# A change to a kernel

A Trainium2 kernel in Tile for eight cores. Each change is traced through the code before it is run; then its result is given, and at the end why.

## The inputs

From the reference program:

~~~python
kernel_name = 'mk_seq_postln_d1_jaxref_r4_4be0c8'
_drawn_inputs = setup_float32
def setup_float32(seed: int=0):
    np.random.seed(seed)
    _w = jnp.asarray
    def _L0_attn_setup():
        import jax, jax.numpy as jnp
        import numpy as np
        D_MODEL = 256
        NHEAD = 16
        WIN = 128
        key = jax.random.key(0)
        k0, k1, k2 = jax.random.split(key, 3)
        B, S = (4, 1024)
        x = jax.random.normal(k0, (B, S, D_MODEL), dtype=jnp.float32)
        Wqkv = jax.random.normal(k1, (D_MODEL, 3 * D_MODEL), dtype=jnp.float32) * 0.02
        bqkv = jnp.zeros((3 * D_MODEL,), dtype=jnp.float32)
        Wout = jax.random.normal(k2, (D_MODEL, D_MODEL), dtype=jnp.float32) * 0.02
        bout = jnp.zeros((D_MODEL,), dtype=jnp.float32)
        return {'x': x, 'Wqkv': Wqkv, 'bqkv': bqkv, 'Wout': Wout, 'bout': bout}
    _L0_attn_in = _L0_attn_setup()
    def _L0_ffn_setup():
        import jax, jax.numpy as jnp
        import numpy as np
        EPS = 1e-05
        def _quantize(W):
            gamma = jnp.mean(jnp.abs(W))
            return jnp.clip(jnp.round(W / (gamma + EPS)), -1.0, 1.0)
        key = jax.random.key(0)
        k_x, k_w1, k_b1, k_w2, k_b2 = jax.random.split(key, 5)
        n_embd = 256
        d_ff = 4 * n_embd
        B, S = (4, 1024)
        bound1 = 1.0 / np.sqrt(n_embd)
        bound2 = 1.0 / np.sqrt(d_ff)
        x = jax.random.normal(k_x, (B, S, n_embd), dtype=jnp.float32)
        W1 = jax.random.uniform(k_w1, (d_ff, n_embd), jnp.float32, -bound1, bound1)
        b1 = jax.random.uniform(k_b1, (d_ff,), jnp.float32, -bound1, bound1)
        W2 = jax.random.uniform(k_w2, (n_embd, d_ff), jnp.float32, -bound2, bound2)
        b2 = jax.random.uniform(k_b2, (n_embd,), jnp.float32, -bound2, bound2)
        return {'x': x, 'W1': W1, 'b1': b1, 'W2': W2, 'b2': b2}
    _L0_ffn_in = _L0_ffn_setup()
    _d = {'L0_attn_x': _L0_attn_in['x'], 'L0_attn_Wqkv': _L0_attn_in['Wqkv'], 'L0_attn_bqkv': _L0_attn_in['bqkv'], 'L0_attn_Wout': _L0_attn_in['Wout'], 'L0_attn_bout': _L0_attn_in['bout'], 'L0_ffn_W1': _L0_ffn_in['W1'], 'L0_ffn_b1': _L0_ffn_in['b1'], 'L0_ffn_W2': _L0_ffn_in['W2'], 'L0_ffn_b2': _L0_ffn_in['b2']}
    _x0 = _d['L0_attn_x']
    _d['L0_attn_x'] = jax.random.normal(jax.random.fold_in(jax.random.key(0), 1), (16, 512, 256), dtype=_x0.dtype)
    del _x0
    return _d
def setup_float32(seed=0):
    import zlib
    import numpy as np
    out = dict(_drawn_inputs(seed))
    spreads = {'L0_attn_bqkv': (0.0, 0.1), 'L0_attn_bout': (0.0, 0.1)}
    factors = {'L0_attn_Wqkv': 8.0, 'L0_ffn_b1': 21.92, 'L0_ffn_b2': 64.0}
    for name, (base, spread) in spreads.items():
        noise = np.random.default_rng([zlib.crc32(name.encode()), seed]).standard_normal(out[name].shape)
        drawn = base * np.exp(spread * noise) if base else spread * noise
        out[name] = jnp.asarray(drawn.astype(out[name].dtype))
    for name, factor in factors.items():
        out[name] = (out[name] * factor).astype(out[name].dtype)
    return out
def setup_inputs():
    return {k: jnp.asarray(v).astype(jnp.bfloat16) for k, v in setup_float32(0).items()}
~~~

## The kernel

This version passes the check below. Parts that the changes do not touch are left out, as marked.

~~~python
import heapq
from contextlib import ExitStack
from concourse import mybir
from concourse.libnrt import (
    PhysicalAddress,
    get_dma_mask_from_physical,
    logical_to_physical_core_id,
)
from concourse.masks import make_identity
ET = mybir.EngineType
ACT = mybir.ActivationFunctionType
OP = mybir.AluOpType
BF = mybir.dt.bfloat16
F32 = mybir.dt.float32
CORES = ("core_a", "core_b", "hbm")
SCALE = 1.0 / 16.0
LN_EPS = 1e-5
Q_EPS = 1e-5
def input_shard_spec():
    return {
        "L0_attn_x": (CORES, None, None),
        "L0_ffn_W1": (CORES, None),
        "L0_ffn_W2": (None, CORES),
    }
PE, AC, DV, PO = "pe", "act", "dve", "pool"
LAT = 180
TICK, WARM_COLS = 3413.0, 3060
T0 = 8650.0
class Bank:
    def __init__(self, tag, n=1):
        self.tag, self.n, self.users, self.left = tag, n, 0, 0
        self.tile = None
class Task:
    __slots__ = ("eng", "cost", "fn", "deps", "prio", "banks", "seq", "start", "end", "left",
                 "outs", "ready", "done_lat", "slots", "mode", "dens")
class Plan:
    def __init__(self, banks):
        self.tasks, self.free, self.count = [], dict(banks), {}
        self.filler = None
        self.base = 0.0
    def add(self, eng, cost, fn, deps=(), prio=None, banks=(), lat=LAT, slots=0, mode=None, dens=1.0):
        k = Task()
        k.eng = eng if isinstance(eng, tuple) else (eng,)
        k.cost = cost if isinstance(cost, dict) else {e: cost for e in k.eng}
        k.fn, k.seq = fn, len(self.tasks)
        k.deps = [d for d in deps if d is not None]
        k.prio = (self.base if prio is None else prio, k.seq)
        k.banks = list(banks) if isinstance(banks, (list, tuple)) else [banks]
        k.slots, k.mode, k.dens = slots, mode, dens
        for b in k.banks:
            b.users += 1
            b.left += 1
        k.outs, k.left, k.ready, k.done_lat = [], len(k.deps), 0.0, lat
        for d in k.deps:
            d.outs.append(k)
        self.tasks.append(k)
        return k
    def clock(self, tick):
        if self.count.get(tick - 1, 0) < WARM_COLS:
            return 1.2
        return 1.95 if self.count.get(tick - 2, 0) >= WARM_COLS else 2.4
    def pe_time(self, k, t, cols):
        if k.mode != self.mode:
            t += 256 / self.clock(int((t + T0) // TICK))
# ... lines 65 to 77 left out
    def wants_filler(self, t):
        tick = int((t + T0) // TICK)
        have, left = self.count.get(tick, 0), (tick + 1) * TICK - T0 - t
        if t < 550 or self.free["misc"] < 2:
            return False
        return t < 2700 or have < 3300 and have + left * self.clock(tick) * 0.9 > WARM_COLS
    def run(self):
        t, busy = 0.0, {}
        self.mode, self.slot, self.block = None, 80, -3000.0
        ready = [k for k in self.tasks if k.left == 0]
        events, order, held = [], [], set()
        remaining = len(self.tasks)
        while remaining:
# ... lines 91 to 126 left out
            while events and events[0][0] <= t:
                _, kind, _, k, e = heapq.heappop(events)
                if kind == 0:
                    remaining -= 1
                    for o in k.outs:
                        o.ready = max(o.ready, t + (k.done_lat if e not in o.eng else 60))
                        o.left -= 1
# ... lines 134 to 138 left out
                elif kind == 1:
                    for b in k.banks:
                        b.left -= 1
                        if b.left == 0:
                            self.free[b.tag] += b.n
        print('PLAN', t + T0)
        for k, e in order:
            k.fn(e)
def row(ap):
    return ap.rearrange("(o n) -> o n", o=1)
class Kernel:
    def __init__(self, tc, ins, outs, es):
        self.tc, self.nc, self.ins, self.out = tc, tc.nc, ins, outs[0]
        self.es = es
        self.const = es.enter_context(tc.sbuf_pool(name="const", bufs=1))
        self.big = es.enter_context(tc.sbuf_pool(name="big", bufs=1))
        self.work = es.enter_context(tc.sbuf_pool(name="work", bufs=2))
        self.psc = es.enter_context(tc.psum_pool(name="psc", bufs=2))
        self.pm = es.enter_context(tc.psum_pool(name="pm", bufs=4))
        self.plan = Plan({"sc": 2, "misc": 4})
    def misc(self, shape, dt, name):
        return self.pm.tile(shape, dt, name=name, tag="misc")
    def load(self):
        nc, ins, c, b = self.nc, self.ins, self.const, self.big
        x = ins["L0_attn_x"][:, :, :].rearrange("b (n p) d -> p b n d", p=128)
        wqkv = ins["L0_attn_Wqkv"][:, :].rearrange("(k p) n -> p k n", p=128)
        self.x = [b.tile([128, 4, 256], BF, name=f"x{i}") for i in range(2)]
        self.wqkv = c.tile([128, 2, 768], BF, name="wqkv")
        self.brow = c.tile([1, 512 + 1024], BF, name="brow")
        nc.sync.dma_start(out=self.x[0][:], in_=x[:, 0])
        nc.scalar.dma_start(out=self.wqkv[:, :, 0:512], in_=wqkv[:, :, 0:512])
        nc.scalar.dma_start(out=self.brow[:, 0:512], in_=row(ins["L0_attn_bqkv"][0:512]))
        nc.scalar.dma_start(out=self.brow[:, 512:1536], in_=row(ins["L0_ffn_b1"][:]))
        self.w1s = c.tile([128, 256], BF, name="w1s")
        self.w2s = c.tile([128, 2, 128], BF, name="w2s")
        nc.sync.dma_start(out=self.w1s[:], in_=ins["L0_ffn_W1"][:, :])
        nc.sync.dma_start(
            out=self.w2s[:], in_=ins["L0_ffn_W2"][:, :].rearrange("(o p) f -> p o f", p=128)
        )
        nc.sync.dma_start(out=self.wqkv[:, :, 512:768], in_=wqkv[:, :, 512:768])
        nc.sync.dma_start(out=self.x[1][:], in_=x[:, 1])
        self.bvb = c.tile([128, 256], BF, name="bvb")
        self.boutb = c.tile([128, 256], BF, name="boutb")
        self.b2b = c.tile([128, 256], BF, name="b2b")
        nc.sync.dma_start(
            out=self.bvb[:], in_=row(ins["L0_attn_bqkv"][512:768]).to_broadcast([128, 256])
        )
        nc.sync.dma_start(
            out=self.boutb[:], in_=row(ins["L0_attn_bout"][:]).to_broadcast([128, 256])
        )
        self.wout = c.tile([128, 2, 256], BF, name="wout")
        nc.sync.dma_start(
            out=self.wout[:],
            in_=ins["L0_attn_Wout"][:, :].rearrange("(k p) n -> p k n", p=128),
        )
        nc.sync.dma_start(out=self.b2b[:], in_=row(ins["L0_ffn_b2"][:]).to_broadcast([128, 256]))
        nc.scalar.preload_act_table_set("natural_log_exp_and_others")
    def warm(self):
        nc = self.nc
        w = self.const.tile([128, 512], BF, name="warm")
        nc.vector.memset(w[:], 0.0)
        def filler(_):
            ps = self.misc([128, 256], F32, "ps_w")
            nc.tensor.matmul(ps[:], lhsT=w[:, 0:128], rhs=w[:, 0:256], start=True, stop=True)
        self.plan.filler = filler
    def consts(self):
        nc, c = self.nc, self.const
        I32 = mybir.dt.int32
        self.one = c.tile([1, 1], BF, name="one")
        nc.vector.memset(self.one[:], 1.0)
        self.ident = c.tile([128, 128], BF, name="ident")
        make_identity(nc, self.ident[:])
        ci = c.tile([128, 64], I32, name="ci")
        pi = c.tile([128, 1], I32, name="pi")
        nc.gpsimd.iota(ci[:], pattern=[[1, 64]], base=0, channel_multiplier=0)
        nc.gpsimd.iota(pi[:], pattern=[[0, 1]], base=0, channel_multiplier=1)
        p2 = c.tile([128, 2], I32, name="p2")
        nc.vector.tensor_scalar(p2[:, 0:1], pi[:], 63, None, op0=OP.bitwise_and)
        nc.vector.tensor_scalar(p2[:, 1:2], pi[:], 16, None, op0=OP.bitwise_and)
        cf = c.tile([128, 64], F32, name="cf")
        nc.vector.tensor_copy(cf[:], ci[:])
        iu = c.tile([128, 1], F32, name="iu")
        nc.vector.tensor_copy(iu[:], p2[:, 0:1])
        self.par = c.tile([128, 2], F32, name="par")
        nc.vector.tensor_scalar(self.par[:, 1:2], p2[:, 1:2], 1.0 / 16.0, None, op0=OP.mult)
        nc.vector.tensor_scalar(
            self.par[:, 0:1], self.par[:, 1:2], -1.0, 1.0, op0=OP.mult, op1=OP.add
        )
        self.masks = c.tile([128, 320], BF, name="masks")
        m = self.masks
        nc.vector.memset(m[:], 1.0)
        lo, hi = slice(0, 64), slice(64, 128)
        for r, cs, op in ((lo, 0, OP.is_le), (lo, 64, OP.is_ge), (hi, 64, OP.is_le),
                          (hi, 128, OP.is_ge), (lo, 192, OP.is_le), (hi, 256, OP.is_ge)):
            nc.vector.tensor_scalar(
                m[r, cs : cs + 64], cf[r, :], iu[r, 0:1], None, op0=op
            )
        self.onz = c.tile([128, 3, 48], BF, name="onz")
        nc.vector.memset(self.onz[:], 1.0)
        nc.vector.memset(self.onz[:, :, 16:32], 0.0)
        nc.vector.memset(self.onz[64:128, 1, :], 0.0)
        nc.vector.memset(self.onz[0:64, 2, :], 0.0)
        self.ones_f = c.tile([128, 128], F32, name="ones_f")
        nc.gpsimd.memset(self.ones_f[:], 1.0)
        self.epsc = c.tile([128, 1], F32, name="epsc")
        nc.vector.memset(self.epsc[:], LN_EPS)
        self.mhalf = c.tile([128, 1], F32, name="mhalf")
        nc.vector.memset(self.mhalf[:], -0.5)
    def v_tiles(self, b, eng):
        nc, p = self.nc, self.big
        vz = [p.tile([128, 8, 48], BF, name=f"vz{b}{i}") for i in range(4)]
        vlo = [None] + [p.tile([128, 8, 48], BF, name=f"vl{b}{i}") for i in range(1, 4)]
        vhi = [p.tile([128, 8, 48], BF, name=f"vh{b}{i}") for i in range(3)]
        for i in range(4):
            eng.memset(vz[i][:, :, 16:32], 0.0)
            if i > 0:
                eng.memset(vlo[i][64:128, :, :], 0.0)
            if i < 3:
                eng.memset(vhi[i][0:64, :, :], 0.0)
        kp = [p.tile([128, 3, 192], BF, name=f"kp{b}{t}") for t in range(2)]
        for t in range(2):
            nc.vector.memset(kp[t][:, :, 64:128], 0.0)
        return dict(b=b, kp=kp, vz=vz, vlo=vlo, vhi=vhi, p=[[None, None], [None, None]], oT=[None, None])
    def evac(self, e):
        return {PE: self.nc.tensor, AC: self.nc.scalar, DV: self.nc.vector, PO: self.nc.gpsimd}[e]
    def bias_cols(self, d, name, lo, hi, dep):
        nc, add = self.nc, self.plan.add
        bk = Bank("misc")
        t = self.const.tile([128, hi - lo], F32, name=name)
        def mm(_):
            bk.tile = self.misc([128, hi - lo], F32, "ps_b")
            for i in range(lo, hi):
                nc.tensor.matmul(
                    bk.tile[:, i - lo : i - lo + 1], lhsT=self.brow[0:1, 128 * i : 128 * i + 128],
                    rhs=self.one[0:1, 0:1], start=True, stop=True,
                )
        k = add(PE, 32 * (hi - lo), mm, [d[dep]], banks=bk, slots=2 * (hi - lo))
        return t, add(DV, 90, lambda _: nc.vector.tensor_copy(t[:], bk.tile[:]), [k], banks=bk)
    def quantize(self, cc, d):
        nc, c, add = self.nc, self.const, self.plan.add
        part = c.tile([128, 2], F32, name="part")
        tot = c.tile([128, 2], F32, name="tot")
        thr = c.tile([128, 2, 2], F32, name="thr")
        wq = c.tile([128, 2, 256], BF, name="wq")
        wn = c.tile([128, 2, 256], BF, name="wn")
        wsh = c.tile([128, 512], BF, name="wsh")
# ... lines 285 to 292 left out
        def bc1(_):
            cc.remote_dma_broadcast_einops(
                self.allsum[:], part[:], remote_sem=cc.sems[0], repeat="R p f -> S p R f"
            )
            cc.wait_inc(cc.sems[0], 16, acquire=[self.allsum[:]])
        def total(_):
            nc.vector.tensor_reduce(
                tot[:], self.allsum[:].rearrange("p r f -> p f r"),
                axis=mybir.AxisListType.X, op=OP.add,
            )
        def bsum(_):
            b1.tile = self.misc([128, 2], F32, "ps_t")
            nc.tensor.matmul(b1.tile[:], lhsT=self.ones_f[:], rhs=tot[:], start=True, stop=True)
# ... lines 306 to 324 left out
        def ev(_):
            nc.vector.tensor_copy(wsh[:], b2.tile[:])
        def bc2(_):
            cc.remote_dma_broadcast_einops(
                self.wall[:], wsh[:], remote_sem=cc.sems[1], repeat="R p f -> S p R f"
            )
            cc.wait_inc(cc.sems[1], 16, acquire=[self.wall[:]])
        k = add(AC, 640, sums, [d["ws"]])
        k = add(PO, 100, bc1, [k], lat=4000)
# ... lines 334 to 338 left out
        return add(PO, 100, bc2, [k], lat=5000)
    def transpose_x(self, st, d):
        nc, b, add = self.nc, st["b"], self.plan.add
        xT = self.big.tile([128, 2, 512], BF, name=f"xT{b}")
# ... lines 343 to 354 left out
            def ev(e, k=k, bk=bk):
                (nc.vector.tensor_copy if e == DV else nc.scalar.copy)(xT[:, k, :], bk.tile[:])
# ... lines 357 to 360 left out
    def project_qk(self, st, t, d):
        nc, b, p, add = self.nc, st["b"], self.big, self.plan.add
        kT = p.tile([128, 512], BF, name=f"kT{b}{t}")
        qT = p.tile([128, 2, 512], BF, name=f"qT{b}{t}")
        st["kT"][t], st["qT"][t] = kT, qT
        deps = []
        for which in (0, 1):
            bk = Bank("misc")
            def mm(_, which=which, bk=bk):
                bk.tile = self.misc([128, 512], F32, "ps_qk")
                o = 256 * which + 128 * t
                for k in range(2):
                    nc.tensor.matmul(
                        bk.tile[:], lhsT=self.wqkv[:, k, o : o + 128], rhs=st["xT"][:, k, :],
                        start=(k == 0), stop=(k == 1),
                    )
# ... lines 377 to 388 left out
            else:
                qp = self.work.tile([128, 512], BF, name="qp")
# ... lines 391 to 399 left out
                    def msk(eng, e=e, qp=qp):
                        nc.vector.tensor_scalar(
                            qT[:, e, :], qp[:], self.par[:, e : e + 1], None, op0=OP.mult
                        )
# ... lines 404 to 414 left out
    def project_v(self, st, d):
        nc, add = self.nc, self.plan.add
        bv = self.bvb[:].rearrange("p (a e d) -> p a e d", e=2, d=16)
        out = []
        for kb in range(4):
            bk = Bank("misc")
            v = st["vz"][kb]
            def mm(_, kb=kb, bk=bk):
                bk.tile = self.misc([128, 256], F32, "ps_v")
                for k in range(2):
                    nc.tensor.matmul(
                        bk.tile[:], lhsT=st["xT"][:, k, 128 * kb : 128 * kb + 128],
                        rhs=self.wqkv[:, k, 512:768], start=(k == 0), stop=(k == 1),
                    )
# ... lines 429 to 441 left out
        st["k_v"] = out
    def mm(self, out, lhsT, rhs, start, pos):
        self.nc.tensor.matmul(
            out, lhsT=lhsT, rhs=rhs, start=start, stop=True, tile_position=pos,
            skip_group_check=True,
        )
    def masked(self, e, view, cols):
        n, w = view.shape[1], view.shape[2]
        m = self.masks[:, cols].unsqueeze(1).to_broadcast([128, n, w])
        eng = self.nc.vector if e == DV else self.nc.gpsimd
        eng.tensor_tensor(view, view, m, op=OP.mult)
    def scores(self, st, u, t, wide, prio=None):
        nc, add = self.nc, self.plan.add
        kT, qT, kp = st["kT"][t], st["qT"][t], st["kp"][t]
        if u == 0:
            segs = [[(kT[:, 128:256], 64, 192, 64), (kp[:, 0, 0:128], 0, 64, 0),
                     (kp[:, 0, 64:192], 0, 64, 192)],
                    [(kT[:, 0:128], 0, 192, 0), (kT[:, 256:384], 192, 64, 192)]]
            cols = [(slice(0, 128), slice(64, 192)), (slice(128, 256), slice(192, 320))]
        else:
            segs = [[(kT[:, 256:384], 0, 192, 256), (kp[:, 2, 0:128], 192, 64, 256),
                     (kp[:, 2, 64:192], 192, 64, 448)],
                    [(kT[:, 384:512], 64, 192, 320), (kT[:, 128:256], 0, 64, 256)]]
            cols = [(slice(128, 256), slice(0, 128)), (slice(0, 128), slice(192, 320))]
        P = self.big.tile([128, 2, 8, 256], BF, name=f"p{st['b']}{u}{t}")
        st["p"][u][t] = P
        done = [[], []]
        for xy in range(2):
            for js in ([range(4)] if wide else [range(0, 2), range(2, 4)]):
                bks = {j: Bank("sc") for j in js if j % 2 == 0}
                def q(_, js=js, xy=xy, bks=bks):
                    for bk in bks.values():
                        bk.tile = self.psc.tile([128, 2, 512], F32, name="ps_s", tag="sc")
                    for i, (src, c0, w, q0) in enumerate(segs[xy]):
                        for j in js:
                            r = slice(32 * j, 32 * j + 32)
                            o = bks[j & 2].tile[:, j & 1, :].rearrange("p (e c) -> p e c", e=2)
                            self.mm(o[:, :, c0 : c0 + w], src[r], qT[r, :, q0 : q0 + w], i == 0,
                                    (32 * j, 0))
                a = add(PE, (640, 512)[xy], q, st["k_qk"][t] + st["k_kp"][t],
                        banks=list(bks.values()), prio=prio, slots=(6, 4)[xy] * len(js),
                        mode="q", dens=1.0 if wide else 0.5)
                for j, bk in bks.items():
                    def ex(_, j=j, xy=xy, bk=bk):
                        nc.scalar.activation(
                            P[:, xy, 2 * j : 2 * j + 4, :],
                            bk.tile[:].rearrange("p s (e c) -> p (s e) c", e=2),
                            ACT.Exp, scale=SCALE,
                        )
                    def mk(e, j=j, xy=xy):
                        pc, mc = cols[xy]
                        self.masked(e, P[:, xy, 2 * j : 2 * j + 4, pc], mc)
                    k = add(AC, 905, ex, [a], banks=bk, prio=prio)
                    done[xy].append(add((DV, PO) if st["b"] and u else (PO, DV),
                                        {PO: 1110, DV: 340}, mk, [k, self.d["tri"]],
                                        prio=prio))
        st["k_p"][u][t] = done
    def edges(self, st, prio=None):
        nc, add = self.nc, self.plan.add
        E = self.big.tile([128, 4, 4, 64], BF, name=f"pe{st['b']}")
        st["edge"] = E
        st["k_e"] = []
        for jp in range(2):
            bk = Bank("sc")
            def q(_, jp=jp, bk=bk):
                bk.tile = self.psc.tile([128, 2, 512], F32, name="ps_s", tag="sc")
                for t in range(2):
                    for hi in range(2):
                        for s in range(2):
                            j = 2 * jp + s
                            r = slice(32 * j, 32 * j + 32)
                            q0 = 320 if hi else 128
                            o = bk.tile[:, s, 128 * t : 128 * t + 128]
                            self.mm(
                                o.rearrange("p (e c) -> p e c", e=2),
                                st["kp"][t][r, 1, 64 * hi : 64 * hi + 128],
                                st["qT"][t][r, :, q0 : q0 + 64], t == 0 and hi == 0, (32 * j, 0),
                            )
            def ex(_, jp=jp, bk=bk):
                nc.scalar.activation(
                    E[:, 2 * jp : 2 * jp + 2].rearrange("p j a c -> p j (a c)"),
                    bk.tile[:, :, 0:256], ACT.Exp, scale=SCALE,
                )
            def mk(e, jp=jp):
                self.masked(
                    e, E[:, 2 * jp : 2 * jp + 2].rearrange("p j a c -> p (j a) c"), slice(64, 128)
                )
            a = add(PE, 512, q, st["k_qk"][0] + st["k_qk"][1] + st["k_kp"][0] + st["k_kp"][1],
                    banks=bk, prio=prio, slots=16, mode="q", dens=0.5)
            k = add(AC, 480, ex, [a], banks=bk, prio=prio)
            st["k_e"].append(add((PO, DV), {PO: 1110, DV: 340}, mk, [k, self.d["tri"]], prio=prio))
    def attend(self, st, u, t, oT, prio_r):
        nc, add = self.nc, self.plan.add
        P, E = st["p"][u][t], st["edge"]
        vz, vlo, vhi = st["vz"], st["vlo"], st["vhi"]
        one = self.onz
        if u == 0:
            ov = [[(vz[1], 0, 64, 192, 64), (vlo[1], 0, 0, 64, 0), (vhi[0], 0, 0, 64, 192)],
                  [(vz[0], 1, 0, 192, 0), (vz[2], 1, 192, 64, 192), (vlo[2], 2, 0, 64, 128)]]
            sv = [[(0, 0, 64, 192, 64), (1, 0, 0, 64, 0), (2, 0, 0, 64, 192)],
                  [(0, 1, 0, 256, 0), (1, 2, 0, 64, 128)]]
        else:
            ov = [[(vz[2], 0, 0, 192, 0), (vlo[3], 0, 192, 64, 0), (vhi[2], 0, 192, 64, 192)],
                  [(vz[3], 1, 64, 192, 64), (vz[1], 1, 0, 64, 0), (vhi[1], 2, 0, 64, 64)]]
            sv = [[(0, 0, 0, 192, 0), (1, 0, 192, 64, 0), (2, 0, 192, 64, 192)],
                  [(0, 1, 0, 256, 0), (2, 2, 0, 64, 64)]]
        bk = Bank("misc")
        def pv(xy):
            if xy == 0:
                bk.tile = self.misc([128, 2, 256], F32, "acc")
            acc = bk.tile
            for so, parts in ((0, ov[xy]), (1, sv[xy])):
                for i, (v, src, c0, w, q0) in enumerate(parts):
                    for e in (1, 0):
                        cs = slice(0, 16) if e == 0 else slice(16, 48)
                        for j in range(4):
                            self.mm(
                                acc[32 * j : 32 * j + 16 + 16 * e, so, q0 : q0 + w],
                                v[:, 4 * t + j, cs] if so == 0 else one[:, v, cs],
                                P[:, src, 2 * j + e, c0 : c0 + w] if src < 2
                                else E[:, j, 2 * t + e, :],
                                xy == 0 and so == 0 and i == 0 and e == 1, (0, 32 * j),
                            )
        lr = self.work.tile([128, 256], F32, name="lr")
        rr = self.work.tile([128, 256], F32, name="rr")
        def ln(_):
            nc.scalar.activation(lr[:], bk.tile[:, 1, :], ACT.Ln)
            nc.scalar.activation(rr[:], lr[:], ACT.Exp, scale=-1.0)
        def mul(_):
            nc.vector.tensor_tensor(oT[:, t, :], bk.tile[:, 0, :], rr[:], op=OP.mult)
        kp = st["k_p"][u][t]
        a = add(PE, 1280, lambda _: pv(0), kp[0] + st["k_v"], banks=bk, slots=96, mode="v")
        a = add(PE, 1280, lambda _: pv(1), kp[1] + st["k_e"] + [a], banks=bk, slots=80,
                mode="v")
        a = add(AC, 700, ln, [a], banks=bk, prio=prio_r)
        return add(DV, 330, mul, [a], banks=bk)
    def attention(self, st, u, prio_r):
        oT = self.work.tile([128, 2, 256], BF, name="oT")
        st["k_o"] = [self.attend(st, u, t, oT, prio_r) for t in range(2)]
        st["oT"] = oT
    def stats(self, y, ky, fast):
        nc, w, add = self.nc, self.work, self.plan.add
        mv = w.tile([128, 2, 2], F32, name="mv")
        rs = w.tile([128, 2], F32, name="rs")
        out = []
        for i in range(2):
            def bn(_, i=i):
                stt = w.tile([128, 6], F32, name="stt")
                nc.vector.bn_stats(stt[:], y[:, i, :])
                nc.vector.bn_aggr(mv[:, i, :], stt[:])
            def rstd(e, i=i):
                if e == PO:
                    nc.gpsimd.tensor_tensor(
                        rs[:, i : i + 1], mv[:, i, 1:2], self.epsc[:], op=OP.add
                    )
                    nc.gpsimd.tensor_tensor(
                        rs[:, i : i + 1], rs[:, i : i + 1], self.mhalf[:], op=OP.pow
                    )
                else:
                    nc.scalar.activation(
                        rs[:, i : i + 1], mv[:, i, 1:2], ACT.Ln, bias=self.epsc[:]
                    )
                    nc.scalar.activation(
                        rs[:, i : i + 1], rs[:, i : i + 1], ACT.Exp, scale=-0.5
                    )
            a = add(DV, 540, bn, [ky[i]])
            out.append(add((AC,) if fast else (PO,), {PO: 800, AC: 300}, rstd, [a],
                           prio=-1 if fast else None))
        return mv, rs, out
    def post(self, st, u, d, fast, hold):
        nc, w, b, add = self.nc, self.work, st["b"], self.plan.add
        z = w.tile([128, 2, 256], BF, name="z")
        zT = w.tile([128, 2, 256], BF, name="zT")
        y = w.tile([128, 2, 256], F32, name="y")
        xb = w.tile([128, 2, 256], F32, name="xb")
        zb = w.tile([128, 2, 256], F32, name="zb")
        hT = w.tile([128, 8, 256], BF, name="hT")
        y2 = w.tile([128, 2, 256], F32, name="y2")
        o = self.big.tile([128, 2, 256], BF, name=f"o{b}{u}")
        oT = st["oT"]
        ky = []
        for i in range(2):
            bk = Bank("misc")
            def xbf(_, i=i):
                nc.gpsimd.tensor_tensor(
                    xb[:, i, :], self.x[b][:, 2 * u + i, :], self.boutb[:], op=OP.add
                )
            def mm(_, i=i, bk=bk):
                bk.tile = self.misc([128, 256], F32, "ps_o")
                for k in range(2):
                    nc.tensor.matmul(
                        bk.tile[:], lhsT=oT[:, k, 128 * i : 128 * i + 128],
                        rhs=self.wout[:, k, :], start=(k == 0), stop=(k == 1),
                    )
            def yf(_, i=i, bk=bk):
                nc.vector.tensor_tensor(y[:, i, :], bk.tile[:], xb[:, i, :], op=OP.add)
# ... lines 638 to 640 left out
        mv, rs, kr = self.stats(y, ky, fast)
        kz, kzb = [], []
        for i in range(2):
            bk = Bank("misc")
            def nrm(_, i=i, mv=mv, rs=rs):
                nc.vector.tensor_scalar(
                    z[:, i, :], y[:, i, :], mv[:, i, 0:1], rs[:, i : i + 1],
                    op0=OP.subtract, op1=OP.mult,
                )
            def zbf(_, i=i):
                nc.gpsimd.tensor_tensor(zb[:, i, :], z[:, i, :], self.b2b[:], op=OP.add)
# ... lines 652 to 657 left out
            def ev(e, i=i, bk=bk):
                dst = zT[:, :, 128 * i : 128 * i + 128]
                (nc.vector.tensor_copy if e == DV else nc.scalar.copy)(dst, bk.tile[:])
# ... lines 661 to 666 left out
        for f2 in range(4):
            bk = Bank("misc")
            def mm(_, f2=f2, bk=bk):
                bk.tile = self.misc([128, 2, 256], F32, "ps_h")
                for f1 in range(2):
                    for k in range(2):
                        nc.tensor.matmul(
                            bk.tile[:, f1, :],
                            lhsT=self.wall[:, 2 * f2 + f1, 128 * k : 128 * k + 128],
                            rhs=zT[:, k, :], start=(k == 0), stop=(k == 1),
                        )
# ... lines 678 to 690 left out
        for i in range(2):
            bk = Bank("misc")
            def mm(_, i=i, bk=bk):
                bk.tile = self.misc([128, 256], F32, "ps_f")
                for f in range(8):
                    nc.tensor.matmul(
                        bk.tile[:], lhsT=hT[:, f, 128 * i : 128 * i + 128],
                        rhs=self.wall[:, f, 256:512], start=(f == 0), stop=(f == 7),
                    )
            def yf(_, i=i, bk=bk):
                nc.vector.tensor_tensor(y2[:, i, :], bk.tile[:], zb[:, i, :], op=OP.add)
            k = add(PE, 2048, mm, kh, banks=bk, slots=16)
            ky.append(add(DV, 340, yf, [k, kzb[i]], banks=bk))
        mv, rs, kr = self.stats(y2, ky, fast)
        out = []
        for i in range(2):
            def nrm(_, i=i, mv=mv, rs=rs):
                nc.vector.tensor_scalar(
                    o[:, i, :], y2[:, i, :], mv[:, i, 0:1], rs[:, i : i + 1],
                    op0=OP.subtract, op1=OP.mult,
                )
            out.append(add(DV, 325, nrm, [kr[i]]))
        return o, out
    def ship(self, cc, ch, first, o, land):
        nc, tc = self.nc, self.tc
        sem = cc.sems[2 + ch]
        n = o.shape[1]
        ov = self.out[:, :, :].rearrange("(r b) (n p) d -> p r (b n) d", r=8, p=128)
        ov = ov[:, :, first : first + n, :]
        for arm in tc.SwitchCoreId([ET.Pool, ET.SP], n=128):
            rank = arm.logical % 8
            base = arm.logical - rank
            phys = [
                logical_to_physical_core_id(base + r, arm.node_id_4, trn_type="TRN2")
                for r in range(8)
            ]
            if rank == 0:
                if ch == 0:
                    cc.wait_entry_barrier(synchronizes=[t[:] for t in self.land])
                inc = sum(
                    bin(get_dma_mask_from_physical(phys[r], phys[0])).count("1")
                    for r in range(1, 8)
                )
                cc.wait_inc(sem, inc, acquire=[land[:]])
                nc.sync.dma_start(out=ov[:, 0], in_=o)
                for i in range(n):
                    nc.sync.dma_start(out=ov[:, 1:8, i, :], in_=land[:, :, i, :])
            else:
                pa = PhysicalAddress.from_phys(phys[0], node_id=arm.node_id_4)
                cc.remote_dma(
                    land[:, rank - 1], o, remote_sem=sem, pid=pa.pnc, routing_id=pa.rid,
                    dma_engine_mask=get_dma_mask_from_physical(phys[rank], phys[0]),
                )
    def run(self):
        tc, nc, b = self.tc, self.nc, self.big
        self.allsum = b.tile([128, 8, 2], F32, name="allsum")
        self.wall = b.tile([128, 8, 512], BF, name="wall")
        self.land = [
            b.tile([128, 7, 2 if i < 3 else 1, 256], BF, name=f"land{i}") for i in range(5)
        ]
        self.load()
        self.warm()
        self.consts()
        st = [self.v_tiles(0, nc.gpsimd), self.v_tiles(1, nc.gpsimd)]
        shared = [self.allsum[:], self.wall[:], *[t[:] for t in self.land]]
        with tc.collective(
            replica_groups=[list(range(8))], shared_outs=shared, sems=7
        ) as cc, tc.manual_schedule(engines={ET.PE, ET.Activation, ET.DVE, ET.Pool}):
            add = self.plan.add
            nop = lambda _: None
# ... lines 761 to 791 left out
            for ch in range(4):
# ... lines 793 to 799 left out
                self.attention(st[bb], u, 0)
                o, ko = self.post(st[bb], u, d, ch == 3, kos[ch - 2] if ch > 1 else [])
                kos.append(ko)
                if ch < 3:
                    add(PO, 250, lambda _, ch=ch, o=o: self.ship(
                        cc, ch, 2 * ch, o[:], self.land[ch]), ko)
                else:
                    for i in range(2):
                        add(PO, 250, lambda _, i=i, o=o: self.ship(
                            cc, 3 + i, 6 + i, o[:, i : i + 1, :], self.land[3 + i]), [ko[i]])
            self.plan.run()
def kernel(tc, ins, outs):
    with ExitStack() as es:
        es.enter_context(tc.nc.allow_low_precision(reason="bf16 operands, fp32 accumulation"))
        Kernel(tc, ins, outs, es).run()
~~~

## The check

Each version is built for the chip and then run in the instruction-level simulator with its race detector on. The run must end, and the outputs must be finite and agree with the reference within bounds. A version can fail by a data race, a semaphore race, a deadlock, NaN or inf, wrong values, a read of memory that it has not written, or a refusal by the build. The simulator fills memory that was never written with NaN and refuses most reads of bytes that still belong to an earlier tile. Tile gives a tile its slot at its first write; tiles of one tag take their slots in the order in which the code first writes them, while other ready work may be reordered; a deadlock over slots is found when the kernel is built. The race detector takes semaphore waits and drains, with what follows from them, as order. Queue order serves between TensorE's matmuls and transposes, except in the row-tile case below; on another engine it does not order a compute instruction's write after an earlier compute instruction's read, whatever the distance. It also counts as data races, when nothing orders them, two engines on one PSUM bank and 32-partition quadrant, reads included; two matmuls from different row tiles of one tiling mode into one bank and quadrant; and two Pool instructions in which different Q7 cores both read or both write the same 16 partitions, the cores being counted from each operand's start partition. A wait on an engine's compute instruction covers its earlier compute instructions. Most reads of SBUF or PSUM bytes last written under another tensor's name are refused, padding included.

## Change 1, to the kernel above

~~~diff
--- before.py
+++ after.py
@@ -16,6 +16,7 @@
 SCALE = 1.0 / 16.0
 LN_EPS = 1e-5
 Q_EPS = 1e-5
+RECIP_SAFE = (4e-18, 2e17)
 def input_shard_spec():
     return {
         "L0_attn_x": (CORES, None, None),
@@ -32,7 +33,7 @@
         self.tile = None
 class Task:
     __slots__ = ("eng", "cost", "fn", "deps", "prio", "banks", "seq", "start", "end", "left",
-                 "outs", "ready", "done_lat", "slots", "mode", "dens")
+                 "outs", "ready", "done_lat", "slots", "mode", "dens", "done")
 class Plan:
     def __init__(self, banks):
         self.tasks, self.free, self.count = [], dict(banks), {}
@@ -43,7 +44,7 @@
         k.eng = eng if isinstance(eng, tuple) else (eng,)
         k.cost = cost if isinstance(cost, dict) else {e: cost for e in k.eng}
         k.fn, k.seq = fn, len(self.tasks)
-        k.deps = [d for d in deps if d is not None]
+        k.deps, k.done = [d for d in deps if d is not None and not d.done], False
         k.prio = (self.base if prio is None else prio, k.seq)
         k.banks = list(banks) if isinstance(banks, (list, tuple)) else [banks]
         k.slots, k.mode, k.dens = slots, mode, dens
@@ -78,7 +79,7 @@
     def wants_filler(self, t):
         tick = int((t + T0) // TICK)
         have, left = self.count.get(tick, 0), (tick + 1) * TICK - T0 - t
-        if t < 550 or self.free["misc"] < 2:
+        if self.filler is None or t < 550 or self.free["misc"] < 2:
             return False
         return t < 2700 or have < 3300 and have + left * self.clock(tick) * 0.9 > WARM_COLS
     def run(self):
@@ -127,6 +128,7 @@
             while events and events[0][0] <= t:
                 _, kind, _, k, e = heapq.heappop(events)
                 if kind == 0:
+                    k.done = True
                     remaining -= 1
                     for o in k.outs:
                         o.ready = max(o.ready, t + (k.done_lat if e not in o.eng else 60))
@@ -141,7 +143,8 @@
                         b.left -= 1
                         if b.left == 0:
                             self.free[b.tag] += b.n
-        print('PLAN', t + T0)
+        if hasattr(self, 'dbg'):
+            print('PLAN', t + T0)
         for k, e in order:
             k.fn(e)
 def row(ap):
@@ -240,6 +243,7 @@
         nc.vector.memset(self.onz[0:64, 2, :], 0.0)
         self.ones_f = c.tile([128, 128], F32, name="ones_f")
         nc.gpsimd.memset(self.ones_f[:], 1.0)
+        nc.gpsimd.memset(self.rmin[:], 1.0)
         self.epsc = c.tile([128, 1], F32, name="epsc")
         nc.vector.memset(self.epsc[:], LN_EPS)
         self.mhalf = c.tile([128, 1], F32, name="mhalf")
@@ -445,6 +449,8 @@
             out, lhsT=lhsT, rhs=rhs, start=start, stop=True, tile_position=pos,
             skip_group_check=True,
         )
+    def clamp(self, view):
+        self.nc.vector.tensor_scalar(view, view, 1e30, None, op0=OP.min)
     def masked(self, e, view, cols):
         n, w = view.shape[1], view.shape[2]
         m = self.masks[:, cols].unsqueeze(1).to_broadcast([128, n, w])
@@ -463,8 +469,11 @@
                      (kp[:, 2, 64:192], 192, 64, 448)],
                     [(kT[:, 384:512], 64, 192, 320), (kT[:, 128:256], 0, 64, 256)]]
             cols = [(slice(128, 256), slice(0, 128)), (slice(0, 128), slice(192, 320))]
-        P = self.big.tile([128, 2, 8, 256], BF, name=f"p{st['b']}{u}{t}")
+        P = st["p"][u][t] or self.big.tile([128, 2, 8, 256], BF, name=f"p{st['b']}{u}{t}")
         st["p"][u][t] = P
+        ones = None
+        if st.get("neg"):
+            ones = ([[self.onef, self.onep[:, 0:128], self.onep[:, 64:192]], [self.onef] * 2])
         done = [[], []]
         for xy in range(2):
             for js in ([range(4)] if wide else [range(0, 2), range(2, 4)]):
@@ -478,6 +487,9 @@
                             o = bks[j & 2].tile[:, j & 1, :].rearrange("p (e c) -> p e c", e=2)
                             self.mm(o[:, :, c0 : c0 + w], src[r], qT[r, :, q0 : q0 + w], i == 0,
                                     (32 * j, 0))
+                            if ones:
+                                self.mm(o[:, :, c0 : c0 + w], ones[xy][i][r],
+                                        self.negm[t][r, :, q0 : q0 + w], False, (32 * j, 0))
                 a = add(PE, (640, 512)[xy], q, st["k_qk"][t] + st["k_kp"][t],
                         banks=list(bks.values()), prio=prio, slots=(6, 4)[xy] * len(js),
                         mode="q", dens=1.0 if wide else 0.5)
@@ -490,6 +502,8 @@
                         )
                     def mk(e, j=j, xy=xy):
                         pc, mc = cols[xy]
+                        if ones:
+                            self.clamp(P[:, xy, 2 * j : 2 * j + 4, :])
                         self.masked(e, P[:, xy, 2 * j : 2 * j + 4, pc], mc)
                     k = add(AC, 905, ex, [a], banks=bk, prio=prio)
                     done[xy].append(add((DV, PO) if st["b"] and u else (PO, DV),
@@ -498,8 +512,9 @@
         st["k_p"][u][t] = done
     def edges(self, st, prio=None):
         nc, add = self.nc, self.plan.add
-        E = self.big.tile([128, 4, 4, 64], BF, name=f"pe{st['b']}")
+        E = st.get("edge") or self.big.tile([128, 4, 4, 64], BF, name=f"pe{st['b']}")
         st["edge"] = E
+        neg = st.get("neg")
         st["k_e"] = []
         for jp in range(2):
             bk = Bank("sc")
@@ -517,12 +532,20 @@
                                 st["kp"][t][r, 1, 64 * hi : 64 * hi + 128],
                                 st["qT"][t][r, :, q0 : q0 + 64], t == 0 and hi == 0, (32 * j, 0),
                             )
+                            if neg:
+                                self.mm(
+                                    o.rearrange("p (e c) -> p e c", e=2),
+                                    self.onep[r, 64 * hi : 64 * hi + 128],
+                                    self.negm[t][r, :, q0 : q0 + 64], False, (32 * j, 0),
+                                )
             def ex(_, jp=jp, bk=bk):
                 nc.scalar.activation(
                     E[:, 2 * jp : 2 * jp + 2].rearrange("p j a c -> p j (a c)"),
                     bk.tile[:, :, 0:256], ACT.Exp, scale=SCALE,
                 )
             def mk(e, jp=jp):
+                if neg:
+                    self.clamp(E[:, 2 * jp : 2 * jp + 2])
                 self.masked(
                     e, E[:, 2 * jp : 2 * jp + 2].rearrange("p j a c -> p (j a) c"), slice(64, 128)
                 )
@@ -530,7 +553,7 @@
                     banks=bk, prio=prio, slots=16, mode="q", dens=0.5)
             k = add(AC, 480, ex, [a], banks=bk, prio=prio)
             st["k_e"].append(add((PO, DV), {PO: 1110, DV: 340}, mk, [k, self.d["tri"]], prio=prio))
-    def attend(self, st, u, t, oT, prio_r):
+    def attend(self, st, u, t, oT, prio_r, check):
         nc, add = self.nc, self.plan.add
         P, E = st["p"][u][t], st["edge"]
         vz, vlo, vhi = st["vz"], st["vlo"], st["vhi"]
@@ -562,11 +585,16 @@
                                 else E[:, j, 2 * t + e, :],
                                 xy == 0 and so == 0 and i == 0 and e == 1, (0, 32 * j),
                             )
+        n = 4 * st["b"] + 2 * u + t
         lr = self.work.tile([128, 256], F32, name="lr")
-        rr = self.work.tile([128, 256], F32, name="rr")
+        rr = self.rr[n]
         def ln(_):
             nc.scalar.activation(lr[:], bk.tile[:, 1, :], ACT.Ln)
-            nc.scalar.activation(rr[:], lr[:], ACT.Exp, scale=-1.0)
+            nc.scalar.activation(
+                rr[:], lr[:], ACT.Exp, scale=-1.0, accum_out=self.rsum[:, n : n + 1]
+            )
+        def top(e):
+            nc.vector.tensor_tensor(self.rmin[:], self.rmin[:], rr[:], op=OP.min)
         def mul(_):
             nc.vector.tensor_tensor(oT[:, t, :], bk.tile[:, 0, :], rr[:], op=OP.mult)
         kp = st["k_p"][u][t]
@@ -574,10 +602,12 @@
         a = add(PE, 1280, lambda _: pv(1), kp[1] + st["k_e"] + [a], banks=bk, slots=80,
                 mode="v")
         a = add(AC, 700, ln, [a], banks=bk, prio=prio_r)
+        if check:
+            self.k_top = add(DV, 195, top, [a, self.k_top], prio=20 if n < 7 else prio_r)
         return add(DV, 330, mul, [a], banks=bk)
-    def attention(self, st, u, prio_r):
+    def attention(self, st, u, prio_r, check=True):
         oT = self.work.tile([128, 2, 256], BF, name="oT")
-        st["k_o"] = [self.attend(st, u, t, oT, prio_r) for t in range(2)]
+        st["k_o"] = [self.attend(st, u, t, oT, prio_r, check) for t in range(2)]
         st["oT"] = oT
     def stats(self, y, ky, fast):
         nc, w, add = self.nc, self.work, self.plan.add
@@ -608,6 +638,125 @@
             out.append(add((AC,) if fast else (PO,), {PO: 800, AC: 300}, rstd, [a],
                            prio=-1 if fast else None))
         return mv, rs, out
+    def verdict(self, cc):
+        nc, c, add = self.nc, self.const, self.plan.add
+        lim = c.tile([128, 2], F32, name="lim")
+        safe = c.tile([128, 2], F32, name="safe")
+        tot = c.tile([128, 1], F32, name="safe_tot")
+        self.flag = c.tile([128, 1], mybir.dt.int32, name="flag")
+        bk = Bank("misc")
+        def own(_):
+            nc.vector.tensor_reduce(
+                lim[:, 0:1], self.rmin[:], axis=mybir.AxisListType.X, op=OP.min
+            )
+            nc.vector.tensor_reduce(
+                lim[:, 1:2], self.rsum[:], axis=mybir.AxisListType.X, op=OP.add
+            )
+            for i, op in enumerate((OP.is_ge, OP.is_le)):
+                nc.vector.tensor_scalar(
+                    safe[:, i : i + 1], lim[:, i : i + 1], RECIP_SAFE[i], None, op0=op
+                )
+        def bc(_):
+            cc.remote_dma_broadcast_einops(
+                self.allsafe[:], safe[:], remote_sem=cc.sems[7], repeat="R p f -> S p R f"
+            )
+            cc.wait_inc(cc.sems[7], 16, acquire=[self.allsafe[:]])
+        def total(_):
+            nc.vector.tensor_reduce(
+                tot[:], self.allsafe[:].rearrange("p r f -> p (r f)"),
+                axis=mybir.AxisListType.X, op=OP.add,
+            )
+        def bsum(_):
+            bk.tile = self.misc([128, 1], F32, "ps_f")
+            nc.tensor.matmul(bk.tile[:], lhsT=self.ones_f[:], rhs=tot[:], start=True, stop=True)
+        def flag(_):
+            nc.vector.tensor_scalar(
+                self.flag[:], bk.tile[:], 128 * 16 - 0.5, None, op0=OP.is_lt
+            )
+        k = add(DV, 550, own, [self.k_top])
+        k = add(PO, 100, bc, [k], lat=4500)
+        k = add(DV, 90, total, [k])
+        k = add(PE, 100, bsum, [k], banks=bk, slots=4)
+        add(DV, 90, flag, [k], banks=bk)
+    def row_max(self, st):
+        nc = self.nc
+        add = self.addm
+        for t in range(2):
+            negm = self.negm[t]
+            for e in range(2):
+                for qb in range(4):
+                    k0, k1 = max(qb - 1, 0), min(qb + 2, 4)
+                    n, off = 128 * (k1 - k0), 128 * (k0 - qb + 1)
+                    cols = self.work.tile([128, 128], BF, name="mcols")
+                    nc.vector.memset(cols[:], 0.0)
+                    for j in range(4):
+                        r = slice(32 * j, 32 * j + 32)
+                        ps = self.misc([128, 384], F32, "ps_m")
+                        nc.tensor.matmul(
+                            ps[:, 0:n], lhsT=st["qT"][t][r, e, 128 * qb : 128 * qb + 128],
+                            rhs=st["kT"][t][r, 128 * k0 : 128 * k1], start=True, stop=True,
+                            tile_position=(32 * j, 0),
+                        )
+                        sm = self.work.tile([128, 384], F32, name="smask")
+                        mx = self.work.tile([128, 1], F32, name="smax")
+                        nc.vector.tensor_tensor(
+                            sm[:, 0:n], ps[:, 0:n], add[:, off : off + n], op=OP.add
+                        )
+                        nc.vector.tensor_reduce(
+                            mx[:], sm[:, 0:n], axis=mybir.AxisListType.X, op=OP.max
+                        )
+                        nc.vector.tensor_scalar(
+                            cols[:, 32 * j : 32 * j + 1], mx[:], -1.0, None, op0=OP.mult
+                        )
+                    pt = self.misc([128, 128], BF, "ps_mt")
+                    nc.tensor.transpose(pt[:], cols[:], self.ident[:])
+                    nc.vector.tensor_copy(negm[:, e, 128 * qb : 128 * qb + 128], pt[:])
+    def exact(self, st, d):
+        nc, tc, c = self.nc, self.tc, self.const
+        ci = c.tile([128, 256], mybir.dt.int32, name="xi")
+        pi = c.tile([128, 1], mybir.dt.int32, name="xp")
+        cf = c.tile([128, 128], F32, name="xf")
+        pf = c.tile([128, 1], F32, name="xpf")
+        nc.gpsimd.iota(ci[:, 0:128], pattern=[[1, 128]], base=0, channel_multiplier=0)
+        nc.gpsimd.iota(pi[:], pattern=[[0, 1]], base=0, channel_multiplier=1)
+        nc.vector.tensor_copy(cf[:], ci[:, 0:128])
+        nc.vector.tensor_copy(pf[:], pi[:])
+        self.addm = c.tile([128, 384], F32, name="addm")
+        nc.vector.memset(self.addm[:, 128:256], 0.0)
+        for o, op in ((0, OP.is_lt), (256, OP.is_gt)):
+            nc.vector.tensor_scalar(
+                self.addm[:, o : o + 128], cf[:], pf[:, 0:1], -1e30, op0=op, op1=OP.mult
+            )
+        self.onep = c.tile([128, 192], BF, name="onep")
+        self.onef = c.tile([128, 128], BF, name="onef")
+        nc.vector.memset(self.onep[:], 1.0)
+        nc.vector.memset(self.onep[:, 64:128], 0.0)
+        nc.vector.memset(self.onef[:], 1.0)
+        self.negm = [self.big.tile([128, 2, 512], BF, name=f"negm{t}") for t in range(2)]
+        land = self.land[0:3] + [self.land[5]]
+        with tc.collective(
+            replica_groups=[list(range(8))], shared_outs=[t[:] for t in land], sems=4
+        ) as cc:
+            for b in range(2):
+                s = st[b]
+                self.row_max(s)
+                s["neg"] = True
+                for key in ("k_v", "k_k", "k_qk", "k_kp"):
+                    s[key] = {0: [], 1: []} if key != "k_v" else []
+                self.plan = Plan({"sc": 2, "misc": 4})
+                for u in range(2):
+                    self.scores(s, u, 0, True)
+                    if u == 0:
+                        self.edges(s)
+                    self.scores(s, u, 1, True)
+                    self.plan.base += 1
+                    self.attention(s, u, 0, False)
+                    o, ko = self.post(s, u, d, False, [])
+                    ch = 2 * b + u
+                    self.plan.add(PO, 250, lambda _, ch=ch, o=o: self.ship(
+                        cc, cc.sems[ch], ch == 0, 2 * ch, o[:], land[ch], land), ko)
+                    self.plan.base += 1
+                self.plan.run()
     def post(self, st, u, d, fast, hold):
         nc, w, b, add = self.nc, self.work, st["b"], self.plan.add
         z = w.tile([128, 2, 256], BF, name="z")
@@ -617,7 +766,7 @@
         zb = w.tile([128, 2, 256], F32, name="zb")
         hT = w.tile([128, 8, 256], BF, name="hT")
         y2 = w.tile([128, 2, 256], F32, name="y2")
-        o = self.big.tile([128, 2, 256], BF, name=f"o{b}{u}")
+        o = self.o[b][u] = self.o[b][u] or self.big.tile([128, 2, 256], BF, name=f"o{b}{u}")
         oT = st["oT"]
         ky = []
         for i in range(2):
@@ -711,9 +860,8 @@
                 )
             out.append(add(DV, 325, nrm, [kr[i]]))
         return o, out
-    def ship(self, cc, ch, first, o, land):
+    def ship(self, cc, sem, entry, first, o, land, lands):
         nc, tc = self.nc, self.tc
-        sem = cc.sems[2 + ch]
         n = o.shape[1]
         ov = self.out[:, :, :].rearrange("(r b) (n p) d -> p r (b n) d", r=8, p=128)
         ov = ov[:, :, first : first + n, :]
@@ -725,8 +873,8 @@
                 for r in range(8)
             ]
             if rank == 0:
-                if ch == 0:
-                    cc.wait_entry_barrier(synchronizes=[t[:] for t in self.land])
+                if entry:
+                    cc.wait_entry_barrier(synchronizes=[t[:] for t in lands])
                 inc = sum(
                     bin(get_dma_mask_from_physical(phys[r], phys[0])).count("1")
                     for r in range(1, 8)
@@ -746,15 +894,21 @@
         self.allsum = b.tile([128, 8, 2], F32, name="allsum")
         self.wall = b.tile([128, 8, 512], BF, name="wall")
         self.land = [
-            b.tile([128, 7, 2 if i < 3 else 1, 256], BF, name=f"land{i}") for i in range(5)
+            b.tile([128, 7, 1 if 3 <= i < 5 else 2, 256], BF, name=f"land{i}") for i in range(6)
         ]
+        self.allsafe = b.tile([128, 8, 2], F32, name="allsafe")
+        self.rr = [b.tile([128, 256], BF, name=f"rr{i}") for i in range(8)]
+        self.rmin = b.tile([128, 256], BF, name="rmin")
+        self.rsum = b.tile([128, 8], F32, name="rsum")
+        self.k_top = None
+        self.o = [[None, None], [None, None]]
         self.load()
         self.warm()
         self.consts()
         st = [self.v_tiles(0, nc.gpsimd), self.v_tiles(1, nc.gpsimd)]
-        shared = [self.allsum[:], self.wall[:], *[t[:] for t in self.land]]
+        shared = [self.allsum[:], self.wall[:], self.allsafe[:], *[t[:] for t in self.land[0:5]]]
         with tc.collective(
-            replica_groups=[list(range(8))], shared_outs=shared, sems=7
+            replica_groups=[list(range(8))], shared_outs=shared, sems=8
         ) as cc, tc.manual_schedule(engines={ET.PE, ET.Activation, ET.DVE, ET.Pool}):
             add = self.plan.add
             nop = lambda _: None
@@ -802,12 +956,20 @@
                 kos.append(ko)
                 if ch < 3:
                     add(PO, 250, lambda _, ch=ch, o=o: self.ship(
-                        cc, ch, 2 * ch, o[:], self.land[ch]), ko)
+                        cc, cc.sems[2 + ch], ch == 0, 2 * ch, o[:], self.land[ch],
+                        self.land[0:5]), ko)
                 else:
                     for i in range(2):
                         add(PO, 250, lambda _, i=i, o=o: self.ship(
-                            cc, 3 + i, 6 + i, o[:, i : i + 1, :], self.land[3 + i]), [ko[i]])
+                            cc, cc.sems[5 + i], False, 6 + i, o[:, i : i + 1, :],
+                            self.land[3 + i], None), [ko[i]])
+            self.plan.base = -2
+            self.verdict(cc)
+            self.plan.dbg = True
             self.plan.run()
+        r = nc.values_load(self.flag[0:1, 0:1], min_val=0, max_val=1)
+        with tc.If(r == 1):
+            self.exact(st, d)
 def kernel(tc, ins, outs):
     with ExitStack() as es:
         es.enter_context(tc.nc.allow_low_precision(reason="bf16 operands, fp32 accumulation"))
~~~

### Trace

1. Hunks in order.
- `RECIP_SAFE`: a pair of limits. `Task.done`: new slot; `add` drops finished deps; `run` sets it.
- `wants_filler` tolerates no filler; the print is guarded by `dbg`.
- `consts`: Pool memset of `rmin` to 1.0.
- `clamp`: DVE min with 1e30 on a view.
- `scores`, `edges`: reuse `P` and `E`; optional extra matmuls with `onef`/`onep` and `negm`.
- `attend`: `rr` becomes `self.rr[n]`, bf16, with `accum_out` into `rsum`; `top` folds into `rmin`.
- `verdict`: `lim`, `safe`, `safe_tot`, `flag`, one misc bank, `cc.sems[7]`, `allsafe`.
- `row_max`, `exact`: new tiles in `work`, `const` and `big`, and a second collective with 4 semaphores.
- `post`: `o` reused. `ship`: semaphore, entry flag and landing list become arguments.
- `run`: `land` grows to 6, new `big` tiles, sems 8, `verdict`, then `values_load` and `tc.If`.

2. `done`: can a dependency be dropped wrongly in the main plan? All main tasks are added before `plan.run()`, and `k.done` is False until then, so nothing is filtered. In `exact`, old tasks such as `d["tri"]` are finished and drop out; `k_v`, `k_k`, `k_qk` and `k_kp` are emptied. The plan order is only the issue order; Tile makes the semaphores. Closed.

3. `rmin`: who writes it first? `self.rmin = b.tile([128, 256], BF, name="rmin")` stands before `self.consts()`, which fills all 256 columns by Pool. `top` then reads and writes the same view on DVE. Tile orders Pool before DVE. Closed.

4. `rsum`: n = 4b + 2u + t gives 0, 1, ..., 7. Column n is written by the second activation of `ln`. `own` reads all 8 columns. `self.k_top` chains: task 0 depends on `a` of n=0, the last on `a` of n=7 and the earlier top. `own` depends on the last, so every `ln` is issued first. Closed.

5. `rr` in bf16: the product is PSUM fp32 by SBUF bf16 into bf16, with one PSUM input, as the Trainium skill's PSUM page demands of VectorE. Rounding the reciprocal costs under 0.4 percent, of the same order as the rounding of `oT`. Values are not threatened by it.

6. Which way does the flag go? q and k have deviation near sqrt(256) × 0.16 = 2.56; a 16-term score has about 26, times 1/16 about 1.6. Denominators stay far below 2.5e17 and `rr` sums far below 2e17. `safe` is 1 twice per partition; eight cores give 16 per partition and `ones_f` gives 128 × 16 = 2048. `is_lt` against 2047.5 gives 0. The branch is built but not taken on this input.

7. `verdict` semaphores: first index 0, ships use `cc.sems[2 + ch]` = 2, 3, 4, then `cc.sems[5 + i]` = 5, 6, and `verdict` uses 7 of 8. No sharing. `wait_inc(cc.sems[7], 16, ...)` has the form of the two older broadcasts, whose count of 16 for the same einops string is used once per semaphore. Closed.

8. Can Pool wait in a cycle between cores? The plan is the same on all cores. If a ship precedes `bc`, ranks 1 to 7 send without waiting and rank 0 proceeds; if `bc` precedes it, all broadcast before they wait. No cycle.

9. `ones_f` matmul with `tot` [128,1] fp32 into one misc bank: freed after `flag`, one column of 4 bytes. Legal. `flag` int32 is written by DVE from PSUM and read by `values_load` afterwards. Closed.

10. `row_max`: four row tiles per block, each with its own `ps_m` misc tile of 384 × 4 = 1536 bytes, so one bank each; row tiles do not meet in a bank. The transpose is bf16 into a bf16 PSUM tile of 128 even elements. Legal.

11. Does everything still fit in SBUF? The Trainium skill's SBUF page puts trn2 at 224 KiB active per partition, about 208 KiB (212,992 bytes) after the descriptor scratch. Before the change, printed tiles only.
- `const`: wqkv 3072, brow 3072, w1s and w2s 1024, three bias rows 1536, wout 1024, warm 1024, ident 256, ci and cf 512, masks 640, onz 288, ones_f 512, wq, wn and wsh 3072: 16,032.
- `big`: x 4096, v tiles 20 × 768 = 15,360, kp 4608, xT 4096, kT 4096, qT 8192, P 8 × 8192 = 65,536, E 4096, o 4096, allsum 64, wall 8192, land 3 × 7168 + 2 × 3584 = 28,672: 151,104.
- `work`, two slots each: qp, lr, rr, oT, z, zT at 2048 make 12,288; y, xb, zb, y2 at 4096 make 16,384; hT 8192: 36,864.
Sum 204,000, under the limit by 8992, small and unseen tiles aside.

12. After the change. Main path: `rr` list 8 × 512 = 4096 less the old 2048, rmin 512, rsum 32, allsafe 64, `land5` 7168: +9824, giving 213,824, already 832 over. `exact`: xi 1024, xf 512, addm 1536, onep 384, onef 256, negm 2 × 2048 = 4096, mcols 2 × 256 = 512, smask 2 × 1536 = 3072: +11,392, giving 225,216. That is 12,224 bytes over 212,992.

13. Could slots be shared to absorb this? Every `big` and `const` tile has a name of its own with `bufs=1`, and without `offset=` slots are shared only within a tag. The pools are entered on one ExitStack and stay open to the end, so `exact` cannot take dead P or land bytes except through the reuse it writes out (`P`, `E`, `o`, `land[0:3]`), counted once above. An untaken `If` still has its tiles placed when built. Against the bare 224 KiB (229,376) the printed sum would fit by 4160 bytes, so the finding rests on the scratch being reserved.

14. The second collective and `SwitchCoreId` inside `tc.If`: whether the builder takes them is not shown; the Trainium skill does not say. The verdict does not lean on it.

15. Weighing: the running path closes in order, values, semaphores and banks. The SBUF total passes the usable 208 KiB by about 12 KiB, and this meets every schedule before any instruction runs. The forecast is that the build refuses the kernel for space; a pass remains possible if the scratch is not carved out here.

Verdict before the run: the build refuses it (chance of passing: 36 in 100).

### Result

The version was refused by the build.

~~~text
ValueError: Not enough space for pool "work" with 37.75 kb per partition, max_allocated=0 in MemoryType.SB. There was 24.84375 kb per partition left
Pool allocated at kernel.py:186
~~~

## Trying a fix

Steps 12 and 13 found this. The message's 37.75 kb is the `work` pool (38,656 bytes); 24.84375 kb (25,440 bytes) remained, so 13,216 must go. `exact` can borrow `xT`, `land3`, `land4` and the slots of `y` and `z`, which suit its shapes and dtypes.

~~~diff
--- before.py
+++ after.py
@@ -688,5 +688,5 @@
                     k0, k1 = max(qb - 1, 0), min(qb + 2, 4)
                     n, off = 128 * (k1 - k0), 128 * (k0 - qb + 1)
-                    cols = self.work.tile([128, 128], BF, name="mcols")
+                    cols = self.work.tile([128, 128], BF, name="mcols", tag="z")
                     nc.vector.memset(cols[:], 0.0)
                     for j in range(4):
@@ -698,5 +698,5 @@
                             tile_position=(32 * j, 0),
                         )
-                        sm = self.work.tile([128, 384], F32, name="smask")
+                        sm = self.work.tile([128, 384], F32, name="smask", tag="y")
                         mx = self.work.tile([128, 1], F32, name="smax")
                         nc.vector.tensor_tensor(
@@ -714,5 +714,5 @@
     def exact(self, st, d):
         nc, tc, c = self.nc, self.tc, self.const
-        ci = c.tile([128, 256], mybir.dt.int32, name="xi")
+        ci = c.tile([128, 128], mybir.dt.int32, name="xi")
         pi = c.tile([128, 1], mybir.dt.int32, name="xp")
         cf = c.tile([128, 128], F32, name="xf")
@@ -733,8 +733,8 @@
         nc.vector.memset(self.onep[:, 64:128], 0.0)
         nc.vector.memset(self.onef[:], 1.0)
-        self.negm = [self.big.tile([128, 2, 512], BF, name=f"negm{t}") for t in range(2)]
-        land = self.land[0:3] + [self.land[5]]
+        self.negm = [s["xT"] for s in st]
+        land = self.land
         with tc.collective(
-            replica_groups=[list(range(8))], shared_outs=[t[:] for t in land], sems=4
+            replica_groups=[list(range(8))], shared_outs=[t[:] for t in land], sems=5
         ) as cc:
             for b in range(2):
@@ -754,6 +754,12 @@
                     o, ko = self.post(s, u, d, False, [])
                     ch = 2 * b + u
-                    self.plan.add(PO, 250, lambda _, ch=ch, o=o: self.ship(
-                        cc, cc.sems[ch], ch == 0, 2 * ch, o[:], land[ch], land), ko)
+                    if ch < 3:
+                        self.plan.add(PO, 250, lambda _, ch=ch, o=o: self.ship(
+                            cc, cc.sems[ch], ch == 0, 2 * ch, o[:], land[ch], land), ko)
+                    else:
+                        for i in range(2):
+                            self.plan.add(PO, 250, lambda _, i=i, o=o: self.ship(
+                                cc, cc.sems[3 + i], False, 6 + i, o[:, i : i + 1, :],
+                                land[3 + i], None), [ko[i]])
                     self.plan.base += 1
                 self.plan.run()
@@ -895,5 +901,5 @@
         self.wall = b.tile([128, 8, 512], BF, name="wall")
         self.land = [
-            b.tile([128, 7, 1 if 3 <= i < 5 else 2, 256], BF, name=f"land{i}") for i in range(6)
+            b.tile([128, 7, 2 if i < 3 else 1, 256], BF, name=f"land{i}") for i in range(5)
         ]
         self.allsafe = b.tile([128, 8, 2], F32, name="allsafe")
~~~

The patch frees 7168 for `land5`, 4096 for `negm`, 3072 for `smask`, 512 for `mcols` and 512 from `xi`: 15,360 bytes against 13,216, leaving 2144. The shared tags rotate only after earlier tiles are finished. New risks are the fifth semaphore and the last exact chunk shipped in halves. The refused build hid whether the second collective, the core switch inside `tc.If` and the new verdict path are accepted, which weighs most. Chance of passing: 52 in 100.

The patched version passed the check.

The run confirms that the space now suffices, and that the build takes the second collective and the core switch under `tc.If`; the patched version was not run on a chip. By step 6 the branch is not taken, so the new values of `exact` went untested. The patch cures the fault for the check. It gives up the single shipment of the last exact chunk. No run shows the `xi` hunk needed: without its 512 bytes, 14,848 are still freed.

## Why change 1 failed

The rule that decides comes from the message and the code: one-slot names and tags of open pools are placed whole, whether or not the branch under `tc.If` is taken. Before the change, the room left in SBUF protected these lines. The limit is likely the 208 KiB of the Trainium skill's SBUF page. Borrowing `xT` is sound because its printed reads are projections, finished before `exact`.

On a chip. The build refuses this version, so no program exists and nothing reaches a chip.

The trace in hindsight. The forecast was right. Steps 11 to 13 decided it, and their sums recount. The shortfall in the message is 992 bytes more than step 12's 12,224: 256 for the padded small tags of `work`, 736 elsewhere.

Step 8 is right that no cycle arises, but its picture of a wait on Pool in "all broadcast before they wait" is false: `wait_inc`, in its default form, executes nothing on Pool, and later accesses to the acquired buffer wait.

Step 13's doubt about the bare 224 KiB is settled: 229,376 would have fitted by the printed sum, and the build refused.

Step 14's doubt is settled by the patched version, which keeps the collective and the core switch inside `tc.If` and passed. It drops the sixth `land` tile, which only `exact` used; without its 7168 bytes, step 12's main path would be 6336 under the limit instead of 832 over.

To carry over. When a change adds tiles of new names in one-slot pools, or new tags in a two-slot pool (each counted twice), add them to the full byte total, those of a branch that is never taken included, and compare with about 208 KiB per partition.
